# A change to a kernel

A Trainium2 kernel in Tile for eight cores. Each change is traced through the code before it is run; then its result is given, and at the end why.

## The inputs

From the reference program:

~~~python
kernel_name = 'mk_seq_preln_d1_jaxref_r4_49629d'
~~~

The reference program's inputs, by name, type and shape, before any split over the cores:

~~~text
L0_attn_x: bfloat16 [16, 512, 256]
L0_attn_wq: bfloat16 [256, 256]
L0_attn_bq: bfloat16 [256]
L0_attn_wk: bfloat16 [256, 256]
L0_attn_bk: bfloat16 [256]
L0_attn_wv: bfloat16 [256, 256]
L0_attn_bv: bfloat16 [256]
L0_attn_wbeta: bfloat16 [256, 16]
L0_attn_bbeta: bfloat16 [16]
L0_attn_wo: bfloat16 [256, 256]
L0_attn_bo: bfloat16 [256]
L0_attn_w1: bfloat16 [256, 1024]
L0_attn_b1: bfloat16 [1024]
L0_attn_w2: bfloat16 [1024, 256]
L0_attn_b2: bfloat16 [256]
L0_attn_ln1_scale: bfloat16 [256]
L0_attn_ln2_scale: bfloat16 [256]
L0_ffn_weight: bfloat16 [256, 256]
L0_ffn_disha: bfloat16 [64, 256]
~~~

## The kernel

This version passes the check below.

~~~python
import numpy as np
import ml_dtypes
import concourse.bass as bass
import concourse.tile as tile
from concourse import mybir
from concourse.kernels.custom_comms import mesh
BF = mybir.dt.bfloat16
F32 = mybir.dt.float32
I32 = mybir.dt.int32
AF = mybir.ActivationFunctionType
OP = mybir.AluOpType
AX = mybir.AxisListType
P = 128
MAGIC = float(0x5F3759DF)
LAG = 9.0
def input_shard_spec():
    return {"L0_attn_x": (("core_a", "core_b", "hbm"), None, None)}
def _consts():
    p = np.arange(P)
    c = np.zeros((P, 800), np.float32)
    c[:, 0:128] = np.eye(P)
    c[0, 128:256] = 1.0
    t = np.arange(32)
    c[:, 256:288] = (p[:, None] % 32 <= t[None, :]).astype(np.float32)
    c[:, 288:416] = (p[:, None] // 16 == p[None, :] // 16).astype(np.float32)
    tt = np.arange(16)
    c[:, 416:672] = -(tt[None, :] <= tt[:, None]).astype(np.float32).reshape(1, 256)
    c[:, 672:800] = -c[:, 288:416]
    f = np.zeros((P, 2), np.float32)
    f[:, 0] = (p % 32 < 16).astype(np.float32)
    f[:, 1] = (p % 32 >= 16).astype(np.float32)
    return c.astype(ml_dtypes.bfloat16), f
def kernel(tc, ins, outs):
    nc = tc.nc
    out = outs[0]
    x = ins["L0_attn_x"]
    g = {k[3:]: v for k, v in ins.items()}
    cb, cf = _consts()
    cb_d = nc.inline_tensor(cb)
    cf_d = nc.inline_tensor(cf)
    U4, H = 4, 16
    UO = (0, 1, 2, 3)
    NS = U4 * H
    from contextlib import ExitStack, nullcontext
    with ExitStack() as es:
        W = es.enter_context(tc.tile_pool(name="w", bufs=1))
        S = es.enter_context(tc.tile_pool(name="s", bufs=2))
        S1 = es.enter_context(tc.tile_pool(name="s1", bufs=1))
        S4 = es.enter_context(tc.tile_pool(name="s4", bufs=4))
        PB = es.enter_context(tc.tile_pool(name="pb", bufs=7, space=bass.MemoryType.PSUM))
        PZ = es.enter_context(tc.tile_pool(name="pz", bufs=1, space=bass.MemoryType.PSUM))
        def bank(dt=F32, alt=False):
            n = 512 if dt == F32 else 1024
            return PB.tile([P, n], dt, name="tl" if alt else "fr", tag="tl" if alt else "fr", bufs=3 if alt else 4)
        warm = W.tile([P, 1], F32, name="warm")
        nc.vector.memset(warm[:], 0.0)
        nc.scalar.activation(out=warm[:], in_=warm[:], func=AF.Gelu_apprx_tanh)
        mm, tr = nc.tensor.matmul, nc.tensor.transpose
        wz = S.tile([P, 256], BF, name="wz", tag="kj")
        nc.vector.memset(wz[:], 0.0)
        scr = bank()
        for _ in range(34):
            mm(scr[:, 0:256], lhsT=wz[:, 0:128], rhs=wz[:], start=True, stop=True)
        xs = []
        for s in range(2):
            xt = W.tile([P, U4, 256], BF, name=f"x{s}")
            for b in range(2):
                (nc.sync if b == 0 else nc.scalar).dma_start(out=xt[:].rearrange("p (i b) d -> p b i d", b=2)[:, b], in_=x[b, 256 * s:256 * s + 256].rearrange("(i p) d -> p i d", p=P))
            xs.append(xt)
            if s == 0:
                cst = W.tile([P, 800], BF, name="cst")
                nc.sync.dma_start(out=cst[:], in_=cb_d[:])
                wraw = S.tile([P, 2, 784], BF, name="wraw", tag="gt")
                lnb = W.tile([P, 14], BF, name="lnb")
                nc.scalar.dma_start(out=lnb[:, 0:2], in_=g["attn_ln1_scale"].rearrange("(k p) -> p k", p=P))
                for nm, o, n in (("attn_wq", 0, 256), ("attn_wk", 256, 256), ("attn_wv", 512, 256), ("attn_wbeta", 768, 16)):
                    nc.sync.dma_start(out=wraw[:, :, o:o + n], in_=g[nm].rearrange("(k p) n -> p k n", p=P))
        ident = cst[:, 0:128]
        onesrow = cst[:, 128:256]
        cmask = cst[:, 256:288]
        dmask = cst[:, 288:416]
        tmask = cst[:, 416:672]
        dneg = cst[:, 672:800]
        brow = W.tile([P, 528], BF, name="brow")
        brow2 = W.tile([P, 512], BF, name="brow2")
        nc.vector.memset(brow[:].bitcast(F32), 0.0)
        for nm, o, n in (("attn_bk", 0, 256), ("attn_bv", 256, 256), ("attn_bbeta", 512, 16)):
            nc.scalar.dma_start(out=brow[0:1, o:o + n], in_=g[nm].rearrange("(o n) -> o n", o=1))
        nc.scalar.dma_start(out=lnb[:, 12:14], in_=g["attn_bq"].rearrange("(k p) -> p k", p=P))
        csf = W.tile([P, 2], F32, name="csf")
        nc.scalar.dma_start(out=csf[:], in_=cf_d[:])
        nc.scalar.dma_start(out=lnb[:, 2:4], in_=g["attn_ln2_scale"].rearrange("(k p) -> p k", p=P))
        nc.scalar.dma_start(out=lnb[:, 4:12], in_=g["attn_b1"].rearrange("(m p) -> p m", p=P))
        for nm, o in (("attn_bo", 0), ("attn_b2", 256)):
            nc.scalar.dma_start(out=brow2[:, o:o + 256], in_=g[nm].rearrange("(o n) -> o n", o=1).broadcast_to([P, 256]))
        wo = W.tile([P, 2, 256], BF, name="wo")
        nc.sync.dma_start(out=wo[:], in_=g["attn_wo"].rearrange("(k p) n -> p k n", p=P))
        w1 = W.tile([P, 2, 1024], BF, name="w1")
        nc.sync.dma_start(out=w1[:], in_=g["attn_w1"].rearrange("(k p) n -> p k n", p=P))
        w2 = W.tile([P, 8, 256], BF, name="w2")
        nc.sync.dma_start(out=w2[:], in_=g["attn_w2"].rearrange("(k p) n -> p k n", p=P))
        wf = W.tile([P, 2, 256], BF, name="wf")
        nc.sync.dma_start(out=wf[:], in_=g["ffn_weight"].rearrange("(k p) n -> p k n", p=P))
        dsh = W.tile([P, 256], BF, name="dsh")
        nc.sync.dma_start(out=dsh[0:64, :], in_=g["ffn_disha"][:, :])
        nc.sync.dma_start(out=dsh[64:128, :], in_=g["ffn_disha"][:, :])
        lnf = W.tile([P, 14], F32, name="lnf")
        nc.vector.tensor_copy(out=lnf[:, 0:2], in_=lnb[:, 0:2])
        wqkv = W.tile([P, 2, 784], BF, name="wqkv")
        perm = lambda t_, o: t_[:, o:o + 16]
        for k in range(2):
            nc.scalar.activation(out=wqkv[:, k, 0:768], in_=wraw[:, k, 0:768], func=AF.Copy, scale=lnf[:, k:k + 1])
            nc.scalar.activation(out=wqkv[:, k, 768:784].rearrange("p (j g q) -> p g j q", j=4, g=2), in_=wraw[:, k, 768:784].rearrange("p (g j q) -> p g j q", g=2, j=4), func=AF.Copy, scale=lnf[:, k:k + 1])
        bbs = W.tile([P, 16], BF, name="bbs")
        nc.vector.tensor_copy(out=bbs[:].rearrange("p (j g q) -> p g j q", j=4, g=2), in_=brow[:, 512:528].rearrange("p (g j q) -> p g j q", g=2, j=4))
        nc.vector.tensor_copy(out=lnf[:, 2:14], in_=lnb[:, 2:14])
        Tbd = W.tile([P, NS, 128], BF, name="Tbd")
        Gbd = W.tile([P, NS, 128], BF, name="Gbd")
        Pbs = [W.tile([P, NS, 128], BF, name=f"Pb{s}") for s in range(2)]
        for t_ in (Gbd, Tbd, Pbs[0], Pbs[1]):
            nc.gpsimd.memset(t_[:].rearrange("p n t -> p (n t)").bitcast(F32), 0.0)
        def rsqrt(xin, n, tag, iters=2):
            y = S.tile([P, n], F32, name="rs_y" + tag)
            t = S.tile([P, n], F32, name="rs_t" + tag)
            nc.vector.tensor_scalar(out=y[:].bitcast(I32), in0=xin.bitcast(I32), scalar1=-0.5, scalar2=MAGIC, op0=OP.mult, op1=OP.add)
            for _ in range(iters):
                nc.vector.tensor_tensor(out=t[:], in0=xin, in1=y[:], op=OP.mult)
                nc.vector.scalar_tensor_tensor(out=t[:], in0=t[:], scalar=-0.5, in1=y[:], op0=OP.mult, op1=OP.mult)
                nc.vector.scalar_tensor_tensor(out=y[:], in0=t[:], scalar=1.5, in1=y[:], op0=OP.add, op1=OP.mult)
            return y
        state = {}
        pz = PZ.tile([P, 64], F32, name="pz")
        hinst = [None]
        def front(s):
            mv = S.tile([P, U4, 2], F32, name="mv")
            with (tc.issue_after(hinst[0].ins) if s else nullcontext()):
                for u in range(U4):
                    st = S4.tile([P, 6], F32, name="st")
                    nc.vector.bn_stats(out=st[:], in_=xs[s][:, u, :])
                    nc.vector.bn_aggr(out=mv[:, u, :], in_=st[:])
            ve = S.tile([P, 2, U4], F32, name="ve")
            nc.vector.tensor_scalar(out=ve[:, 0, :], in0=mv[:, :, 1], scalar1=1e-5, scalar2=None, op0=OP.add)
            nc.vector.tensor_scalar(out=ve[:, 1, :], in0=mv[:, :, 1], scalar1=1.0 + 1e-6, scalar2=1e-11, op0=OP.mult, op1=OP.add)
            rs2 = rsqrt(ve[:].rearrange("p a u -> p (a u)"), 2 * U4, "a")
            rstd, rc = rs2[:, 0:U4], rs2[:, U4:2 * U4]
            x1 = W.tile([P, U4, 256], BF, name=f"x1_{s}")
            h = S1.tile([P, U4, 256], BF, name="h")
            for u in range(U4):
                hinst[0] = nc.vector.tensor_scalar(out=h[:, u, :], in0=xs[s][:, u, :], scalar1=mv[:, u, 0:1], scalar2=rc[:, u:u + 1], op0=OP.subtract, op1=OP.mult)
            yield 0
            hT = S1.tile([P, 2, 512], BF, name="hT")
            for k in range(2):
                pt = bank(BF, k == 1)
                for u in range(U4):
                    tr(pt[:, u * 128:(u + 1) * 128], h[:, u, k * 128:(k + 1) * 128], ident)
                nc.scalar.copy(out=hT[:, k, :], in_=pt[:, 0:512])
            yield 2
            KV = W.tile([P, U4, 2, 256], BF, name=f"KV{s}")
            ss = S.tile([P, U4, H], F32, name="ss")
            for u in range(U4):
                p1 = bank(F32, u % 2 == 1)
                for k in range(2):
                    mm(p1[:], lhsT=hT[:, k, u * 128:(u + 1) * 128], rhs=wqkv[:, k, 256:768], start=(k == 0), stop=False)
                mm(p1[:], lhsT=onesrow, rhs=brow[:, 0:512], start=False, stop=True)
                nc.scalar.copy(out=KV[:, u, :, :].rearrange("p a e -> p (a e)"), in_=p1[:])
                ksq = S.tile([P, 256], BF, name="ksq", tag="kj")
                nc.scalar.activation(out=ksq[:], in_=p1[:, 0:256], func=AF.Square)
                nc.vector.tensor_reduce(out=ss[:, u, :], in_=ksq[:].rearrange("p (h e) -> p h e", e=16), axis=AX.X, op=OP.add)
            yield 6
            KQT = W.tile([P, 2, 2, 512], BF, name=f"KQT{s}")
            for gi in range(2):
                pq = bank()
                for k in range(2):
                    mm(pq[:], lhsT=wqkv[:, k, gi * 128:(gi + 1) * 128], rhs=hT[:, k, :], start=(k == 0), stop=(k == 1))
                nc.scalar.activation(out=KQT[:, gi, 1, :], in_=pq[:], func=AF.Identity, bias=lnf[:, 12 + gi:13 + gi])
            pbt = bank()
            for u in range(U4):
                sl = slice(u * 16, u * 16 + 16)
                for k in range(2):
                    mm(pbt[:, sl], lhsT=hT[:, k, u * 128:(u + 1) * 128], rhs=wqkv[:, k, 768:784], start=(k == 0), stop=False)
                mm(pbt[:, sl], lhsT=onesrow, rhs=bbs[:], start=False, stop=True)
            bt = S.tile([P, NS], F32, name="bt")
            nc.scalar.activation(out=bt[:], in_=pbt[:, 0:64], func=AF.Tanh, scale=0.5)
            beta = S.tile([P, NS], BF, name="beta")
            nc.vector.tensor_scalar(out=beta[:], in0=bt[:], scalar1=0.5, scalar2=0.5, op0=OP.mult, op1=OP.add)
            ssf = ss[:].rearrange("p u h -> p (u h)")
            yk = rsqrt(ssf, NS, "k")
            nk = S.tile([P, U4, H], F32, name="nk")
            nkf = nk[:].rearrange("p u h -> p (u h)")
            nc.vector.tensor_tensor(out=nkf, in0=ssf, in1=yk[:], op=OP.mult)
            nc.vector.tensor_scalar(out=nkf, in0=nkf, scalar1=1e-6, scalar2=None, op0=OP.add)
            nc.vector.reciprocal(out=nkf, in_=nkf)
            for u in range(U4):
                kv_ = KV[:, u, 0, :].rearrange("p (h e) -> p h e", e=16)
                nc.vector.tensor_tensor(out=kv_, in0=kv_, in1=nk[:, u, :].unsqueeze(2).broadcast_to([P, H, 16]), op=OP.mult)
            yield 12
            KTm = S1.tile([P, 2, 2, 512], BF, name="KTm")
            pt = bank(BF)
            for gi in range(2):
                for u in range(U4):
                    tr(pt[:, gi * 512 + u * 128:gi * 512 + (u + 1) * 128], KV[:, u, 0, gi * 128:(gi + 1) * 128], ident)
            nc.scalar.copy(out=KQT[:, :, 0, :], in_=pt[:].rearrange("p (g n) -> p g n", g=2))
            for q in range(2):
                nc.vector.tensor_scalar(out=KTm[:, q, :, :], in0=KQT[:, :, 0, :], scalar1=csf[:, q:q + 1], scalar2=None, op0=OP.mult)
            yield 15
            GP = S.tile([P, NS, 2, 32], BF, name="GP")
            for up in range(2):
                gb = [bank() for _ in range(4)]
                yield 15 + 3 * up
                for u2 in range(2):
                    u = up * 2 + u2
                    for gq in range(4):
                        gi, q = gq // 2, gq % 2
                        for r in range(4):
                            tk = slice(u * 128 + 32 * r, u * 128 + 32 * r + 32)
                            for j in range(4):
                                sl = slice(32 * j, 32 * j + 32)
                                mm(gb[j][32 * r:32 * r + 32, (u2 * 4 + gq) * 64:(u2 * 4 + gq + 1) * 64].rearrange("p (a t) -> p a t", a=2),
                                                 lhsT=KTm[sl, q, gi, tk], rhs=KQT[sl, gi, :, tk], start=True, stop=True)
                for j in range(4):
                    dst = GP[:].rearrange("p (u j m) a t -> p u j (m a t)", u=4, j=4)[:, 2 * up:2 * up + 2, j, :]
                    nc.scalar.copy(out=dst, in_=gb[j][:].rearrange("p (u n) -> p u n", u=2))
                praw = GP[:, 32 * up:32 * up + 32, 1, :]
                nc.vector.tensor_tensor(out=praw, in0=praw, in1=cmask.unsqueeze(1).broadcast_to([P, 32, 32]), op=OP.mult)
            for r in range(4):
                nc.sync.dma_start(out=Pbs[s][32 * r:32 * r + 32, :, 32 * r:32 * r + 32], in_=GP[32 * r:32 * r + 32, :, 1, :])
            yield 22
            for u in range(U4):
                nc.gpsimd.tensor_scalar(out=x1[:, u, :], in0=xs[s][:, u, :], scalar1=mv[:, u, 0:1], scalar2=rstd[:, u:u + 1], op0=OP.subtract, op1=OP.mult)
                nc.gpsimd.tensor_tensor(out=x1[:, u, :], in0=x1[:, u, :], in1=brow2[:, 0:256], op=OP.add)
                nc.gpsimd.tensor_tensor(out=xs[s][:, u, :], in0=xs[s][:, u, :], in1=brow2[:, 256:512], op=OP.add)
            bl_p = bank(BF)
            for hf in range(2):
                sl = slice(64 * hf, 64 * hf + 64)
                tr(bl_p[sl, 0:64], beta[sl, :], cst[sl, 64 * hf:64 * hf + 64])
            nbl = S.tile([P, 4, 16], BF, name="nbl")
            nc.vector.tensor_scalar(out=nbl[:].rearrange("p u t -> p (u t)"), in0=bl_p[:, 0:64], scalar1=-1.0, scalar2=None, op0=OP.mult)
            BM = S1.tile([P, 16, 4, 16], BF, name="BM")
            for u in range(4):
                nc.gpsimd.tensor_tensor(out=BM[:, :, u, :], in0=tmask.rearrange("p (t j) -> p t j", t=16), in1=nbl[:, u, :].unsqueeze(1).broadcast_to([P, 16, 16]), op=OP.mult)
            AL = S1.tile([P, 16, 16, 4], BF, name="AL")
            for par in range(2):
                gl = bank(BF, par == 1)
                for t in range(16):
                    for hf in range(2):
                        sl = slice(64 * hf, 64 * hf + 64)
                        tr(gl[sl, t * 64:(t + 1) * 64], GP[sl, :, 0, par * 16 + t], cst[sl, 64 * hf:64 * hf + 64])
                glv = gl[:].rearrange("p (t c q s) -> p c t q s", t=16, c=2, q=2)
                for c2 in range(2):
                    nc.vector.tensor_tensor(out=AL[:, :, :, c2 * 2 + par], in0=glv[:, c2, :, par, :], in1=nbl[:, c2 * 2 + par, :].unsqueeze(2).broadcast_to([P, 16, 16]), op=OP.mult)
            nc.gpsimd.memset(AL[:].rearrange("p t s u -> p (t s) u")[:, 0:256:17, :], 1.0)
            yield 27
            for t in range(1, 15):
                n = 15 - t
                tmp = S.tile([P, 56 * 4], BF, name="tmp")
                tv = tmp[:, 0:n * t * 4].rearrange("p (s j u) -> p s j u", s=n, j=t)
                nc.vector.tensor_tensor(out=tv, in0=AL[:, t + 1:16, t, :].unsqueeze(2).broadcast_to([P, n, t, 4]), in1=AL[:, t, 0:t, :].unsqueeze(1).broadcast_to([P, n, t, 4]), op=OP.mult)
                nc.vector.tensor_tensor(out=AL[:, t + 1:16, 0:t, :], in0=AL[:, t + 1:16, 0:t, :], in1=tv, op=OP.add)
            yield 37
            TL = S1.tile([P, 16, 4, 16], BF, name="TL")
            nc.vector.tensor_tensor(out=TL[:], in0=AL[:].rearrange("p t s u -> p t u s"), in1=BM[:], op=OP.mult)
            tp = bank(BF, True)
            for t in range(16):
                for hf in range(2):
                    sl = slice(64 * hf, 64 * hf + 64)
                    tr(tp[sl, t * 64:(t + 1) * 64], TL[sl, t, :, :].rearrange("p u s -> p (u s)"), cst[sl, 64 * hf:64 * hf + 64])
            Tc = S1.tile([P, NS, 2, 16], BF, name="Tc")
            tpv = tp[:].rearrange("p (t n) -> p n t", t=16)
            nc.scalar.activation(out=Tc[:, :, 0, :], in_=tpv, func=AF.Copy, scale=csf[:, 0:1])
            nc.vector.tensor_scalar(out=Tc[:, :, 1, :], in0=tpv, scalar1=csf[:, 1:2], scalar2=None, op0=OP.mult)
            if s == 1:
                yield "X0"
            for r in range(4):
                nc.sync.dma_start(out=Gbd[32 * r:32 * r + 16, :, 32 * r + 16:32 * r + 32], in_=GP[32 * r:32 * r + 16, :, 0, 16:32])
            for r, eng in ((2, nc.scalar.copy), (0, nc.vector.tensor_copy), (3, nc.gpsimd.tensor_copy), (1, nc.vector.tensor_copy)):
                eng(out=Tbd[32 * r:32 * r + 32, :, 32 * r:32 * r + 32], in_=Tc[32 * r:32 * r + 32, :, :, :].rearrange("p n q t -> p n (q t)"))
            yield 42
            Xf = S.tile([P, U4, 2, 256], BF, name="Xf")
            hslot = lambda hh: (hh % 8) // 2 * 4 + hh // 8 * 2 + hh % 2
            cv = lambda t_, hh: t_.rearrange("p (a e) -> p a e", a=2)[:, :, hh * 16:(hh + 1) * 16]
            fl = lambda t_: t_.rearrange("p a e -> p (a e)")
            X0 = S1.tile([P, U4, 2, 256], BF, name="X0", tag="Tc")
            B1 = S1.tile([P, U4, 2, 256], BF, name="B1", tag="KTm")
            def apply(M, src, evac):
                for u in UO:
                    pa = bank(F32, u % 2 == 1)
                    for hh in range(H):
                        mm(cv(pa[:], hh), lhsT=M[:, u * 16 + hslot(hh), :], rhs=src[:, u, :, hh * 16:(hh + 1) * 16], start=True, stop=True)
                    evac(u, pa)
            apply(Tbd, KV, lambda u, pa: nc.scalar.mul(out=fl(X0[:, u]), in_=pa[:], mul=-1.0))
            yield 44
            for u in UO:
                pa = bank(F32, u % 2 == 1)
                mm(pa[:], lhsT=ident, rhs=fl(KV[:, u]), start=True, stop=False)
                for hh in range(H):
                    mm(cv(pa[:], hh), lhsT=Gbd[:, u * 16 + hslot(hh), :], rhs=X0[:, u, :, hh * 16:(hh + 1) * 16], start=False, stop=(hh == H - 1))
                (nc.vector.tensor_copy if u % 2 else nc.scalar.copy)(out=fl(B1[:, u]), in_=pa[:])
            yield 46
            apply(Tbd, B1, lambda u, pa: nc.scalar.copy(out=fl(Xf[:, u]), in_=pa[:]))
            done[f"X{s}"] = 1
            yield 49
            WTn = S.tile([P, 2, 512], BF, name="WTn")
            pt = bank(BF)
            for gi in range(2):
                for u in range(U4):
                    tr(pt[:, gi * 512 + u * 128:gi * 512 + (u + 1) * 128], Xf[:, u, 0, gi * 128:(gi + 1) * 128], ident)
            nc.scalar.mul(out=WTn[:].rearrange("p g n -> p (g n)"), in_=pt[:], mul=-1.0)
            yield 50
            if s == 1:
                yield "scan0"
            Fb = S1.tile([P, 2, 4, 4, 128], BF, name="Fb")
            Dc = S1.tile([P, 8, 4, 16], BF, name="Dc")
            def trans_op(i2):
                fb = [bank() for _ in range(4)]
                for bg in range(4):
                    u, gi = i2 * 2 + bg // 2, bg % 2
                    gs = slice(gi * 128, gi * 128 + 128)
                    for r in range(4):
                        qs = slice(32 * r, 32 * r + 32)
                        mm(fb[r][:, bg * 128:(bg + 1) * 128], lhsT=Xf[qs, u, 0, gs], rhs=KV[qs, u, 0, gs], start=True, stop=True)
                for r in range(4):
                    nc.vector.tensor_tensor(out=Fb[:, i2, r, :, :], in0=fb[r][:].rearrange("p (m n) -> p m n", m=4), in1=dneg.unsqueeze(1).broadcast_to([P, 4, 128]), op=OP.mult)
            trans_op(0)
            yield 51
            db = [bank() for _ in range(4)]
            for i2 in range(2):
                for bg in range(4):
                    u, gi = i2 * 2 + bg // 2, bg % 2
                    for j in range(4):
                        hs = slice(gi * 128 + 32 * j, gi * 128 + 32 * j + 32)
                        o = i2 * 128 + bg * 32
                        for r in range(4):
                            qs = slice(32 * r, 32 * r + 32)
                            mm(db[r][32 * j:32 * j + 32, o:o + 32], lhsT=KV[qs, u, 0, hs], rhs=Xf[qs, u, 1, hs], start=True, stop=True)
            for r in range(4):
                dv = db[r][:, 0:256].rearrange("p (m e) -> p m e", e=32)
                dt_ = S1.tile([P, 8, 16], F32, name="dt")
                nc.scalar.activation(out=dt_[:], in_=dv[:, :, 0:16], func=AF.Copy, scale=csf[:, 0:1])
                nc.vector.scalar_tensor_tensor(out=Dc[:, 2 * r:2 * r + 2].rearrange("p i m e -> p (i m) e"), in0=dv[:, :, 16:32], scalar=csf[:, 1:2], in1=dt_[:], op0=OP.mult, op1=OP.add)
            yield 53
            trans_op(1)
            yield 55
            state[s] = dict(x1=x1, KV=KV, KQT=KQT, Xf=Xf, WTn=WTn, Dc=Dc, Fb=Fb)
        Zall = W.tile([P, 17, 64], BF, name="Zall")
        nc.gpsimd.memset(Zall[:, 0, :], 0.0)
        def scan(s):
            Dc, Fb = state[s]["Dc"], state[s]["Fb"]
            for cc in range(8):
                c, i2 = 8 * s + cc, cc // 4
                slot = cc % 4 * 2 + i2
                if cc % 4 == 0:
                    Zw = state[s, i2] = S.tile([P, 4, 4, 8, 16], BF, name="Zw")
                if c < 15:
                    mm(pz[:], lhsT=ident, rhs=Dc[:, slot, :, :].rearrange("p m e -> p (m e)"), start=(c == 0), stop=True, skip_group_check=True)
                    if c:
                        for bg in range(4):
                            mm(pz[:, bg * 16:(bg + 1) * 16], lhsT=Fb[:, i2, cc % 4, bg, :], rhs=Zall[:, c, bg * 16:(bg + 1) * 16], start=False, stop=True, skip_group_check=True)
                    nc.vector.tensor_copy(out=Zall[:, c + 1, :], in_=pz[:])
                if c:
                    (nc.gpsimd if cc % 2 else nc.vector).tensor_tensor(out=Zw[:, cc % 4], in0=Zall[:, c, :].rearrange("p (m e) -> p m e", e=16).unsqueeze(2).broadcast_to([P, 4, 8, 16]),
                                                                       in1=dmask.rearrange("p (h e) -> p h e", e=16).unsqueeze(1).broadcast_to([P, 4, 8, 16]), op=OP.mult)
                if cc % 4 == 3:
                    done[f"Z{s}{i2}"] = 1
                yield 56 + 0.8 * cc
            done[f"scan{s}"] = 1
        hslot_ = lambda hh: (hh % 8) // 2 * 4 + hh // 8 * 2 + hh % 2
        def tail(s, i2):
            yield f"Z{s}{i2}"
            st = state[s]
            Xf, WTn, KQT, x1, Zw = st["Xf"], st["WTn"], st["KQT"], st["x1"], state[s, i2]
            f2 = lambda t_: t_.rearrange("p b e -> p (b e)")
            us = [2 * i2, 2 * i2 + 1]
            z0 = s == 0 and i2 == 0
            rs_ = range(1, 4) if z0 else range(4)
            zs = lambda r, b, gi: Zw[:, r, b * 2 + gi, :, :].rearrange("p h e -> p (h e)")
            pu = bank(F32, s == 0)
            Uc = S.tile([P, 2, 256], BF, name="Uc")
            for b, u in enumerate(us):
                for gi in range(2):
                    o = b * 256 + gi * 128
                    for r in rs_:
                        mm(pu[32 * r:32 * r + 32, o:o + 128], lhsT=WTn[:, gi, u * 128 + 32 * r:u * 128 + 32 * r + 32], rhs=zs(r, b, gi), start=True, stop=True, skip_group_check=True)
            puv = pu[:].rearrange("p (b e) -> p b e", b=2)
            if z0:
                nc.scalar.copy(out=Uc[0:32], in_=Xf[0:32, us[0]:us[1] + 1, 1, :])
                for r in rs_:
                    q_ = slice(32 * r, 32 * r + 32)
                    nc.vector.tensor_tensor(out=Uc[q_], in0=puv[q_], in1=Xf[q_, us[0]:us[1] + 1, 1, :], op=OP.add)
            else:
                nc.vector.tensor_tensor(out=Uc[:], in0=puv, in1=Xf[:, us[0]:us[1] + 1, 1, :], op=OP.add)
            yield 2
            po = bank(F32, s == 0)
            def intra(st0):
                for b, u in enumerate(us):
                    for hh in range(H):
                        mm(po[:, b * 256 + hh * 16:b * 256 + (hh + 1) * 16], lhsT=Pbs[s][:, u * 16 + hslot_(hh), :], rhs=Uc[:, b, hh * 16:(hh + 1) * 16], start=(st0 and b == 0 and hh == 0), stop=True, skip_group_check=True)
            if z0:
                intra(True)
            for b, u in enumerate(us):
                for gi in range(2):
                    o = b * 256 + gi * 128
                    for r in rs_:
                        mm(po[32 * r:32 * r + 32, o:o + 128], lhsT=KQT[:, gi, 1, u * 128 + 32 * r:u * 128 + 32 * r + 32], rhs=zs(r, b, gi), start=(not z0 and b == 0 and gi == 0), stop=True, skip_group_check=True)
            if not z0:
                intra(False)
            ob = S.tile([P, 2, 256], BF, name="ob")
            nc.scalar.copy(out=f2(ob[:]), in_=po[:])
            yield 4
            def transposed(src, name, eng):
                pt = bank(BF, s == 0)
                for k in range(2):
                    for b in range(2):
                        tr(pt[:, (k * 2 + b) * 128:(k * 2 + b + 1) * 128], src[:, b, k * 128:(k + 1) * 128], ident)
                t_ = S.tile([P, 2, 256], BF, name=name)
                eng(out=f2(t_[:]), in_=pt[:, 0:512])
                return t_
            oT = transposed(ob, "oT", nc.scalar.copy)
            yield 5.5
            pa = bank(F32, s == 0)
            for b, u in enumerate(us):
                o = b * 256
                for k in range(2):
                    mm(pa[:, o:o + 256], lhsT=oT[:, k, b * 128:(b + 1) * 128], rhs=wo[:, k, :], start=(k == 0), stop=(k == 1))
            ab = S.tile([P, 2, 256], BF, name="ab", bufs=3)
            nc.vector.tensor_tensor(out=f2(ab[:]), in0=pa[:], in1=f2(x1[:, us[0]:us[1] + 1, :]), op=OP.add)
            sa = S.tile([P, 2], F32, name="sa")
            for b in range(2):
                junk = S.tile([P, 256], BF, name="junk", tag="kj")
                nc.scalar.activation(out=junk[:], in_=ab[:, b, :], func=AF.Square, accum_out=sa[:, b:b + 1])
            abx = S1.tile([P, 2, 256], BF, name="abx")
            nc.gpsimd.tensor_tensor(out=f2(abx[:]), in0=f2(ab[:]), in1=f2(xs[s][:, us[0]:us[1] + 1, :]), op=OP.add)
            nc.vector.tensor_scalar(out=sa[:], in0=sa[:], scalar1=1.0 / 256, scalar2=1e-6, op0=OP.mult, op1=OP.add)
            ra = rsqrt(sa[:], 2, "c")
            h2 = S.tile([P, 2, 256], BF, name="h2")
            for b in range(2):
                nc.vector.tensor_scalar(out=h2[:, b, :], in0=ab[:, b, :], scalar1=ra[:, b:b + 1], scalar2=None, op0=OP.mult)
            yield 9
            h2T = transposed(h2, "h2T", nc.scalar.copy)
            gt = S.tile([P, 8, 256], BF, name="gt", tag="gt")
            for m in range(8):
                yield 10.5 + 0.6 * m
                if m % 2 == 0:
                    pm = bank(F32, s == 0)
                o = m % 2 * 256
                for k in range(2):
                    mm(pm[:, o:o + 256], lhsT=w1[:, k, m * 128:(m + 1) * 128], rhs=h2T[:, k, :], start=(k == 0), stop=(k == 1))
                nc.scalar.activation(out=gt[:, m, :], in_=pm[:, o:o + 256], func=AF.Gelu_apprx_tanh, bias=lnf[:, 4 + m:5 + m])
            yield 16
            px = bank(F32, s == 0)
            x2 = S.tile([P, 2, 256], BF, name="x2")
            mv = S.tile([P, 2, 2], F32, name="mv2")
            for b, u in enumerate(us):
                o = slice(b * 256, b * 256 + 256)
                for m in range(8):
                    mm(px[:, o], lhsT=gt[:, m, b * 128:(b + 1) * 128], rhs=w2[:, m, :], start=(m == 0), stop=(m == 7))
            nc.vector.tensor_tensor(out=f2(x2[:]), in0=px[:], in1=f2(abx[:]), op=OP.add)
            for b in range(2):
                st6 = S4.tile([P, 6], F32, name="st6")
                nc.vector.bn_stats(out=st6[:], in_=x2[:, b, :])
                nc.vector.bn_aggr(out=mv[:, b, :], in_=st6[:])
            v2 = S.tile([P, 2], F32, name="v2")
            nc.vector.tensor_scalar(out=v2[:], in0=mv[:, :, 1], scalar1=1e-5, scalar2=None, op0=OP.add)
            rs = rsqrt(v2[:], 2, "d")
            h3 = S.tile([P, 2, 256], BF, name="h3")
            for b in range(2):
                nc.vector.tensor_scalar(out=h3[:, b, :], in0=x2[:, b, :], scalar1=mv[:, b, 0:1], scalar2=rs[:, b:b + 1], op0=OP.subtract, op1=OP.mult)
            yield 20
            h3T = transposed(h3, "h3T", nc.scalar.copy)
            yield 22
            pf = bank(F32, s == 0)
            for b in range(2):
                o = slice(b * 256, b * 256 + 256)
                for k in range(2):
                    mm(pf[:, o], lhsT=h3T[:, k, b * 128:(b + 1) * 128], rhs=wts["weff"][:, k, :], start=(k == 0), stop=(k == 1))
            ys = S.tile([P, 2, 256], BF, name="ys")
            nc.vector.tensor_tensor(out=f2(ys[:]), in0=pf[:], in1=f2(x2[:]), op=OP.add)
            yield 24
            every = (Pbs[0] if s == 0 else Tbd)[:, 32 * i2:32 * i2 + 32, :].rearrange("p n t -> p (n t)").rearrange("p (r f) -> p r f", r=8)
            mesh.tile_mesh_allgather_device(tc, every, f2(ys[:]), "R p f -> S p R f", replica_groups=[list(range(8))], stream=f"g{s}{i2}")
            t0 = 256 * s + 128 * i2
            ev = every.rearrange("p r (b d) -> p (r b) d", b=2)
            for hh in range(2):
                nc.sync.dma_start(out=out[8 * hh:8 * hh + 8, t0:t0 + 128, :].rearrange("n p d -> p n d"), in_=ev[:, 8 * hh:8 * hh + 8, :])
        wts = {}
        done = {}
        def weight_prep():
            for k in range(2):
                nc.scalar.activation(out=w1[:, k, :], in_=w1[:, k, :], func=AF.Copy, scale=lnf[:, 2 + k:3 + k])
            wts["weff"] = weff = W.tile([P, 2, 256], BF, name="weff")
            pw = bank(BF)
            for ko in range(2):
                for kd in range(2):
                    tr(pw[:, kd * 256 + ko * 128:kd * 256 + ko * 128 + 128], wf[:, ko, kd * 128:(kd + 1) * 128], ident)
            nc.vector.tensor_tensor(out=weff[:], in0=pw[:, 0:512].rearrange("p (k n) -> p k n", k=2), in1=dsh[:].unsqueeze(1).broadcast_to([P, 2, 256]), op=OP.add)
        def stream(s):
            yield from front(s)
            if s == 0:
                weight_prep()
            yield from scan(s)
        live = [stream(0), stream(1)] + [tail(s, i2) for s in range(2) for i2 in range(2)]
        off = [0.0, LAG] + [0.0] * 4
        clock = list(off)
        need = [None] * 6
        stamp = {}
        while any(live):
            k = min((k for k in range(6) if live[k] and (need[k] is None or need[k] in stamp)), key=lambda k: max(clock[k], stamp.get(need[k], 0.0)))
            if need[k] is not None:
                off[k] += max(0.0, stamp[need[k]] - clock[k])
                clock[k] = max(clock[k], stamp[need[k]])
                need[k] = None
            try:
                v = next(live[k])
                if isinstance(v, str):
                    need[k] = v
                else:
                    clock[k] = off[k] + v
            except StopIteration:
                live[k] = None
            for d in done:
                stamp.setdefault(d, clock[k])
~~~

## The check

Each version is built for the chip and then run in the instruction-level simulator with its race detector on. The run must end, and the outputs must be finite and agree with the reference within bounds. A version can fail by a data race, a semaphore race, a deadlock, NaN or inf, wrong values, a read of memory that it has not written, or a refusal by the build. The simulator fills memory that was never written with NaN and refuses most reads of bytes that still belong to an earlier tile. Tile gives a tile its slot at its first write; tiles of one tag take their slots in the order in which the code first writes them, while other ready work may be reordered; a deadlock over slots is found when the kernel is built.

## Change 1, to the kernel above

~~~diff
--- before.py
+++ after.py
@@ -70,11 +70,11 @@
             if s == 0:
                 cst = W.tile([P, 800], BF, name="cst")
                 nc.sync.dma_start(out=cst[:], in_=cb_d[:])
-                wraw = S.tile([P, 2, 784], BF, name="wraw", tag="gt")
+                wqkv = W.tile([P, 2, 784], BF, name="wqkv")
                 lnb = W.tile([P, 14], BF, name="lnb")
                 nc.scalar.dma_start(out=lnb[:, 0:2], in_=g["attn_ln1_scale"].rearrange("(k p) -> p k", p=P))
                 for nm, o, n in (("attn_wq", 0, 256), ("attn_wk", 256, 256), ("attn_wv", 512, 256), ("attn_wbeta", 768, 16)):
-                    nc.sync.dma_start(out=wraw[:, :, o:o + n], in_=g[nm].rearrange("(k p) n -> p k n", p=P))
+                    nc.sync.dma_start(out=wqkv[:, :, o:o + n], in_=g[nm].rearrange("(k p) n -> p k n", p=P))
         ident = cst[:, 0:128]
         onesrow = cst[:, 128:256]
         cmask = cst[:, 256:288]
@@ -106,11 +106,6 @@
         nc.sync.dma_start(out=dsh[64:128, :], in_=g["ffn_disha"][:, :])
         lnf = W.tile([P, 14], F32, name="lnf")
         nc.vector.tensor_copy(out=lnf[:, 0:2], in_=lnb[:, 0:2])
-        wqkv = W.tile([P, 2, 784], BF, name="wqkv")
-        perm = lambda t_, o: t_[:, o:o + 16]
-        for k in range(2):
-            nc.scalar.activation(out=wqkv[:, k, 0:768], in_=wraw[:, k, 0:768], func=AF.Copy, scale=lnf[:, k:k + 1])
-            nc.scalar.activation(out=wqkv[:, k, 768:784].rearrange("p (j g q) -> p g j q", j=4, g=2), in_=wraw[:, k, 768:784].rearrange("p (g j q) -> p g j q", g=2, j=4), func=AF.Copy, scale=lnf[:, k:k + 1])
         bbs = W.tile([P, 16], BF, name="bbs")
         nc.vector.tensor_copy(out=bbs[:].rearrange("p (j g q) -> p g j q", j=4, g=2), in_=brow[:, 512:528].rearrange("p (g j q) -> p g j q", g=2, j=4))
         nc.vector.tensor_copy(out=lnf[:, 2:14], in_=lnb[:, 2:14])
@@ -153,7 +148,10 @@
                 pt = bank(BF, k == 1)
                 for u in range(U4):
                     tr(pt[:, u * 128:(u + 1) * 128], h[:, u, k * 128:(k + 1) * 128], ident)
-                nc.scalar.copy(out=hT[:, k, :], in_=pt[:, 0:512])
+                if k == 0:
+                    nc.scalar.activation(out=hT[:, k, :], in_=pt[:, 0:512], func=AF.Copy, scale=lnf[:, k:k + 1])
+                else:
+                    nc.vector.tensor_scalar(out=hT[:, k, :], in0=pt[:, 0:512], scalar1=lnf[:, k:k + 1], scalar2=None, op0=OP.mult)
             yield 2
             KV = W.tile([P, U4, 2, 256], BF, name=f"KV{s}")
             ss = S.tile([P, U4, H], F32, name="ss")
@@ -177,7 +175,7 @@
             for u in range(U4):
                 sl = slice(u * 16, u * 16 + 16)
                 for k in range(2):
-                    mm(pbt[:, sl], lhsT=hT[:, k, u * 128:(u + 1) * 128], rhs=wqkv[:, k, 768:784], start=(k == 0), stop=False)
+                    mm(pbt[:, sl].rearrange("p (j g q) -> p j g q", j=4, g=2), lhsT=hT[:, k, u * 128:(u + 1) * 128], rhs=wqkv[:, k, 768:784].rearrange("p (g j q) -> p j g q", g=2, j=4), start=(k == 0), stop=False)
                 mm(pbt[:, sl], lhsT=onesrow, rhs=bbs[:], start=False, stop=True)
             bt = S.tile([P, NS], F32, name="bt")
             nc.scalar.activation(out=bt[:], in_=pbt[:, 0:64], func=AF.Tanh, scale=0.5)
@@ -222,8 +220,13 @@
                     nc.scalar.copy(out=dst, in_=gb[j][:].rearrange("p (u n) -> p u n", u=2))
                 praw = GP[:, 32 * up:32 * up + 32, 1, :]
                 nc.vector.tensor_tensor(out=praw, in0=praw, in1=cmask.unsqueeze(1).broadcast_to([P, 32, 32]), op=OP.mult)
-            for r in range(4):
-                nc.sync.dma_start(out=Pbs[s][32 * r:32 * r + 32, :, 32 * r:32 * r + 32], in_=GP[32 * r:32 * r + 32, :, 1, :])
+            def spread():
+                for r in range(4):
+                    nc.sync.dma_start(out=Gbd[32 * r:32 * r + 16, :, 32 * r + 16:32 * r + 32], in_=GP[32 * r:32 * r + 16, :, 0, 16:32])
+                for r in range(4):
+                    nc.sync.dma_start(out=Pbs[s][32 * r:32 * r + 32, :, 32 * r:32 * r + 32], in_=GP[32 * r:32 * r + 32, :, 1, :])
+            if s == 0:
+                spread()
             yield 22
             for u in range(U4):
                 nc.gpsimd.tensor_scalar(out=x1[:, u, :], in0=xs[s][:, u, :], scalar1=mv[:, u, 0:1], scalar2=rstd[:, u:u + 1], op0=OP.subtract, op1=OP.mult)
@@ -256,7 +259,8 @@
                 tv = tmp[:, 0:n * t * 4].rearrange("p (s j u) -> p s j u", s=n, j=t)
                 nc.vector.tensor_tensor(out=tv, in0=AL[:, t + 1:16, t, :].unsqueeze(2).broadcast_to([P, n, t, 4]), in1=AL[:, t, 0:t, :].unsqueeze(1).broadcast_to([P, n, t, 4]), op=OP.mult)
                 nc.vector.tensor_tensor(out=AL[:, t + 1:16, 0:t, :], in0=AL[:, t + 1:16, 0:t, :], in1=tv, op=OP.add)
-            yield 37
+            if s == 1:
+                yield 37
             TL = S1.tile([P, 16, 4, 16], BF, name="TL")
             nc.vector.tensor_tensor(out=TL[:], in0=AL[:].rearrange("p t s u -> p t u s"), in1=BM[:], op=OP.mult)
             tp = bank(BF, True)
@@ -268,10 +272,11 @@
             tpv = tp[:].rearrange("p (t n) -> p n t", t=16)
             nc.scalar.activation(out=Tc[:, :, 0, :], in_=tpv, func=AF.Copy, scale=csf[:, 0:1])
             nc.vector.tensor_scalar(out=Tc[:, :, 1, :], in0=tpv, scalar1=csf[:, 1:2], scalar2=None, op0=OP.mult)
+            yield 37
             if s == 1:
                 yield "X0"
-            for r in range(4):
-                nc.sync.dma_start(out=Gbd[32 * r:32 * r + 16, :, 32 * r + 16:32 * r + 32], in_=GP[32 * r:32 * r + 16, :, 0, 16:32])
+            if s == 1:
+                spread()
             for r, eng in ((2, nc.scalar.copy), (0, nc.vector.tensor_copy), (3, nc.gpsimd.tensor_copy), (1, nc.vector.tensor_copy)):
                 eng(out=Tbd[32 * r:32 * r + 32, :, 32 * r:32 * r + 32], in_=Tc[32 * r:32 * r + 32, :, :, :].rearrange("p n q t -> p n (q t)"))
             yield 42
@@ -406,15 +411,19 @@
             ob = S.tile([P, 2, 256], BF, name="ob")
             nc.scalar.copy(out=f2(ob[:]), in_=po[:])
             yield 4
-            def transposed(src, name, eng):
+            def transposed(src, name, sc=None):
                 pt = bank(BF, s == 0)
                 for k in range(2):
                     for b in range(2):
                         tr(pt[:, (k * 2 + b) * 128:(k * 2 + b + 1) * 128], src[:, b, k * 128:(k + 1) * 128], ident)
                 t_ = S.tile([P, 2, 256], BF, name=name)
-                eng(out=f2(t_[:]), in_=pt[:, 0:512])
+                if sc is None:
+                    nc.scalar.copy(out=f2(t_[:]), in_=pt[:, 0:512])
+                else:
+                    nc.scalar.activation(out=t_[:, 0], in_=pt[:, 0:256], func=AF.Copy, scale=lnf[:, sc:sc + 1])
+                    nc.vector.tensor_scalar(out=t_[:, 1], in0=pt[:, 256:512], scalar1=lnf[:, sc + 1:sc + 2], scalar2=None, op0=OP.mult)
                 return t_
-            oT = transposed(ob, "oT", nc.scalar.copy)
+            oT = transposed(ob, "oT")
             yield 5.5
             pa = bank(F32, s == 0)
             for b, u in enumerate(us):
@@ -435,7 +444,7 @@
             for b in range(2):
                 nc.vector.tensor_scalar(out=h2[:, b, :], in0=ab[:, b, :], scalar1=ra[:, b:b + 1], scalar2=None, op0=OP.mult)
             yield 9
-            h2T = transposed(h2, "h2T", nc.scalar.copy)
+            h2T = transposed(h2, "h2T", 2)
             gt = S.tile([P, 8, 256], BF, name="gt", tag="gt")
             for m in range(8):
                 yield 10.5 + 0.6 * m
@@ -465,7 +474,7 @@
             for b in range(2):
                 nc.vector.tensor_scalar(out=h3[:, b, :], in0=x2[:, b, :], scalar1=mv[:, b, 0:1], scalar2=rs[:, b:b + 1], op0=OP.subtract, op1=OP.mult)
             yield 20
-            h3T = transposed(h3, "h3T", nc.scalar.copy)
+            h3T = transposed(h3, "h3T")
             yield 22
             pf = bank(F32, s == 0)
             for b in range(2):
@@ -484,8 +493,6 @@
         wts = {}
         done = {}
         def weight_prep():
-            for k in range(2):
-                nc.scalar.activation(out=w1[:, k, :], in_=w1[:, k, :], func=AF.Copy, scale=lnf[:, 2 + k:3 + k])
             wts["weff"] = weff = W.tile([P, 2, 256], BF, name="weff")
             pw = bank(BF)
             for ko in range(2):
~~~

### Trace

1. Hunks in order.
   - (a) `wraw` (pool S, tag "gt") goes. The four weight DMAs now land in `wqkv` (pool W).
   - (b) The four scaling activations and `perm` go.
   - (c) The `hT` evacuation multiplies by `lnf[:, k:k+1]`: k=0 on ScalarE, k=1 on VectorE.
   - (d) The beta matmul permutes through its access patterns.
   - (e) `spread()` holds the Gbd and Pbs DMAs. It runs before `yield 22` for s=0 and after "X0" for s=1.
   - (f) The first `yield 37` stays only for s=1, and a new `yield 37` follows the Tc writes.
   - (g) `transposed` gains `sc`. h2T is scaled by `lnf[:, 2:4]` on two engines.
   - (h) The w1 scaling leaves `weight_prep`.

2. Names and writers. `wqkv` columns 0:256, 256:512, 512:768 and 768:784 are written by the loop over `("attn_wq", 0, 256)` to `("attn_wbeta", 768, 16)`, so all 784 columns are covered for both k. No printed line still uses `wraw` or `perm`. The tag "gt" now serves only the `gt` tiles, 8·256·2 = 4096 bytes against wraw's 3136, so the slot size is unchanged. `wqkv` already existed, so SBUF does not grow.

3. Is the scale on the right axis? Previously row p of chunk k of the weight was multiplied by `lnf[p, k]`, loaded as `"(k p) -> p k"`. Now `hT[:, k, :]` comes from `h[:, u, k*128:(k+1)*128]` transposed, so partition p holds feature k·128+p. The contraction sums over p and k, and the factor may sit on either operand. The consumers of hT are KV (rhs columns 256:768), Q (columns gi·128) and beta (768:784), all of which used the scaled weights before. The bias rows enter through `onesrow` or `bias=` and were never scaled by ln1. The algebra holds; only the bf16 rounding moves.

4. Operand legality in (c). VectorE reads a bf16 PSUM tile as its single tensor input, takes an fp32 `[P,1]` scalar from SBUF and writes bf16 to SBUF. The Trainium skill's PSUM page allows PSUM reads of any dtype at aligned addresses, and the VectorE page allows a per-partition scalar. The k=0 and k=1 tiles come from "fr" and "tl", so they are different banks. `lnf[:, 0:2]` is written by the `tensor_copy` ahead of `front`.

5. Beta permutation. Old: weight position (j,g,q) held source (g,j,q). New rhs view: `"p (g j q) -> p j g q"`, with steps j=2, g=8, q=1 and shape 4×2×2. The output view `"p (j g q) -> p j g q"` is contiguous, steps 4, 2, 1.
   - First: j=0,g=0,q=0 takes source 0 into column 0.
   - Middle: j=1,g=1,q=0 takes source 8+2=10 into column 4+2=6. The old rule put source g=1,j=1,q=0, which is 10, at 1·4+1·2=6. Equal.
   - Last: source 8+6+1=15 into column 15.

   The bias matmul then adds `bbs`, permuted the same way, to the same 16 columns. The start flags are unchanged: each u opens its group only after the earlier u has finished, so clearing earlier bits loses no sum. The rhs has one partition dim and three free dims, within the 4-D operand layout.

6. Early Gbd DMA for s=0. It reads `GP[..., 0, 16:32]`, filled by `nc.scalar.copy(out=dst, ...)` for both `up`. The later `praw` product touches index 1 only, so half 0 is final. Gbd's zero fill by `nc.gpsimd.memset` is traced before `front`, so the DMA follows it by a tracked write-after-write. The Pbs[0] DMA reads GP half 1 after the mask product, as before.

7. Can the s=1 spread overwrite Gbd while stream 0 still reads it? Gbd is one tile for both. For s=1 the DMAs come after `yield "X0"`, and `done[f"X{s}"] = 1` is set after stream 0's B1 matmuls and its second apply are traced. So the tracker sees those reads first and orders the write behind them. Pbs[1] is filled there too; its only reader is `intra` in tail(1), gated by "Z1…", which scan(1) sets afterwards. GP has bufs=2 and only two tiles, so holding GP(1) longer blocks no slot.

8. Slot order of tag "Tc", bufs=1, shared by `Tc` and `X0`. If Tc(1) were written before X0(0), X0(0) would wait on Tc(1), whose release needs the s=1 Tbd copies, which wait for stream 0's Tbd reads: a cycle. The clocks decide.
   - Stream 0 at 27 runs the loop, TL and Tc(0), then goes to 37; at 37 it makes the Tbd copies, then 42.
   - At 42 it writes X0(0), then 44; at 44 B1(0), then 46.
   - Stream 1 has offset 9: at 36 it runs the loop and yields 37, so its clock is 46.
   - At the tie of 46, `min` returns the first k, which is 0. Stream 0 runs its second apply, goes to 49 and stamps "X0".
   - Then stream 1 at 46 writes Tc(1), yields 37 (46 again), and yields "X0".

   The order is Tc(0), X0(0), Tc(1), X0(1), with no cycle. The `if s == 1: yield 37` is what keeps Tc(1) from being traced at 36.

9. Other tags moved by (f). TL(0) and tp(0) are now traced at 27, ahead of AL(1) and BM(1) at 31. Hence all of AL(0)'s and BM(0)'s readers precede their successors in the single slots, which is safer than the old order. tp(0) takes a "tl" bank before stream 1's `gl`; its readers (the two Tc writes) depend on stream 0 alone, so that bank is freed. KTm(1) is traced at 21 and B1(0) at 44, unchanged.

10. `transposed` with sc=2. pt column (k·2+b)·128 puts k=0 in 0:256 and k=1 in 256:512. `t_[:, 0]` takes `lnf[:, 2:3]` and `t_[:, 1]` takes `lnf[:, 3:4]`, the ln2 scales loaded into `lnb[:, 2:4]`. w1 rows of chunk k contract with `h2T[:, k, :]`, so removing w1's scaling balances exactly. The calls for oT and h3T pass no scale, as before, and no call still passes `eng`.

11. Do ScalarE and VectorE collide on pt? Both halves lie in one 2 KiB bank, and the Trainium skill's PSUM page says even two reads there raise `PSUM_COLLISION`. They are two accesses to one tile, and Tile serializes any same-bank pair of different engines within a tensor. The suspicion ends there.

12. Weighing. No fault was found. The riskiest new access is the early Gbd/Tc tracing; it is closed by the tie at 46 resolved to stream 0 and by `yield "X0"` ahead of the s=1 `spread()`. What remains is a slight rounding change and unseen builder checks on the 4-D matmul patterns. The forecast is that the version passes.

Verdict before the run: it passes the check (chance of passing: 88 in 100).

### Result

The version passed the check.

## Why change 1 passed

A near version deadlocked:

~~~text
concourse.bass_interp.DeadlockException: Deadlock detected!
Tile X0_1388 (needed by I-1407, InstActivation from kernel.py::293) is waiting for a slot of tag 'Tc' of pool 's1' (bufs=1); all of that tag's slots are held by Tc_1380.
Tile tl_1519 (needed by I-1520, InstMatmult from kernel.py::297) is waiting for a slot of tag 'tl' (without tag= or offset=, a tile's tag is its name) of pool 'pb' (bufs=3); all of that tag's slots are held by tl_1408, tl_1444, tl_1481.
If the tiles on a line above must be live at the same time, raise bufs= for their tag or give some of them another tag.
[cut]
~~~

From that version to this one:

~~~diff
--- before.py
+++ after.py
@@ -260,4 +260,6 @@
                 nc.vector.tensor_tensor(out=tv, in0=AL[:, t + 1:16, t, :].unsqueeze(2).broadcast_to([P, n, t, 4]), in1=AL[:, t, 0:t, :].unsqueeze(1).broadcast_to([P, n, t, 4]), op=OP.mult)
                 nc.vector.tensor_tensor(out=AL[:, t + 1:16, 0:t, :], in0=AL[:, t + 1:16, 0:t, :], in1=tv, op=OP.add)
+            if s == 1:
+                yield 37
             TL = S1.tile([P, 16, 4, 16], BF, name="TL")
             nc.vector.tensor_tensor(out=TL[:], in0=AL[:].rearrange("p t s u -> p t u s"), in1=BM[:], op=OP.mult)
~~~

The weakest place is tag "Tc" of pool `s1` (bufs=1), shared by `Tc` and `X0 = S1.tile(..., tag="Tc")`. The code's clock loop fixes the order of first writes. Stream 0 traces Tc at 27, X0 at 42 and its second `apply(Tbd, B1, ...)` at 46. Stream 1, offset 9, reaches its recursion at 27 + 9 = 36. The added `if s == 1:` / `yield 37` sends it to 46 before TL and Tc. X0(0) at 42 comes before 46, so the order is Tc(0), X0(0), Tc(1), X0(1). The tie at 46, which `min` gives to the lower k, only puts stream 0's second apply ahead of Tc(1).

Without those two lines stream 1 runs straight on at 36 and writes Tc(1) before stream 0's X0 at 42. That fits the message: `X0_1388` waits while "all of that tag's slots are held by Tc_1380". The numbering says that Tc_1380 is stream 1's: the seven numbers between it and X0_1388 are its two Tc writes, stream 0's four Tbd copies and Xf. Between stream 1's own Tc and X0 the eight `spread()` DMAs would lie as well, and between stream 0's own pair all that stream 1 traces at 31 and 36. Its release needs the Tbd copies, traced after `yield "X0"`, which overwrite the Tbd that stream 0's X0 and Xf matmuls still read. X0 waits for Tc, Tc for those matmuls, and Xf's depend on X0. The full 'tl' tag looks like a consequence: `tl_1408` can be the bank of an `apply` whose evacuation needs X0. In the passing kernel an unconditional `yield 37` before TL did this work.

The trace in hindsight. Step 8 decided it: it found the shared slot, named the cycle, worked the tie at 46 and said that `if s == 1: yield 37` keeps Tc(1) from being traced at 36. The near version's run shows that cycle on the same tag. Recounted: 27 + 9 = 36, 37 + 9 = 46, the beta indices 10 into 6 and 15 into 15, and 8·256·2 = 4096 against 3136. Step 12 credits the tie at 46 too much: X0(0) is already traced at 42, so Tc(1) at 46 follows it whichever stream wins the tie. The pass settles in the simulator the doubt about the rearranged matmul operands and the rounding shift; a run on a chip is not run. Step 11 rests on Tile serializing same-bank engine pairs, not on a printed line.

To carry over. When a yield is moved in interleaved generator streams that share a bufs=1 tag, recompute each stream's clock, offset and ties included, and list the first writes of that tag in traced order; a tile traced before an earlier stream's tile on which its own release depends closes a cycle.
